# A change to a kernel

A Trainium2 kernel in raw Bass. Each change is traced through the code before it is run; then its result is given, and at the end why.

## The inputs

The reference program's inputs, by name, type and shape:

~~~text
L0_attn_x: float32 [2, 2048, 128]
L0_attn_Wq: float32 [128, 128]
L0_attn_Wk: float32 [128, 128]
L0_attn_Wv: float32 [128, 128]
L0_attn_Wo: float32 [128, 128]
L0_attn_delta: float32 [128]
L0_attn_G1: float32 [128, 64]
L0_attn_G2: float32 [64, 128]
L0_attn_norm_w: float32 [128]
L0_ffn_wqkv: float32 [2, 128, 1536]
L0_ffn_q_scale: float32 [2, 64]
L0_ffn_k_scale: float32 [2, 64]
L0_ffn_wo: float32 [2, 512, 128]
L0_ffn_ln_g: float32 [2, 128]
L0_ffn_ln_b: float32 [2, 128]
L0_ffn_w1: float32 [2, 128, 682]
L0_ffn_b1: float32 [2, 682]
L0_ffn_w2: float32 [2, 341, 128]
L0_ffn_b2: float32 [2, 128]
L0_c: float32 [2, 128]
L0_wmod: float32 [128, 768]
L1_attn_W_A: float32 [16, 128]
L1_attn_W_V: float32 [128, 128]
L1_attn_W_O: float32 [128, 128]
L1_attn_b_O: float32 [128]
L1_ffn_gate_w: float32 [16, 128]
L1_ffn_expert_w: float32 [16, 128, 128]
L1_ffn_expert_b: float32 [16, 128]
L1_c: float32 [2, 128]
L1_wmod: float32 [128, 768]
~~~

## The kernel

This version passes the check below. Parts that the changes do not touch are left out, as marked.

~~~python
from contextlib import ExitStack
from typing import Callable, NamedTuple
import concourse.bass as bass
import numpy as np
from concourse import mybir
F32 = mybir.dt.float32
BF16 = mybir.dt.bfloat16
U32 = mybir.dt.uint32
ALU = mybir.AluOpType
ACT = mybir.ActivationFunctionType
AX_X = mybir.AxisListType.X
P = 128
B, T, E = 2, 2048, 128
NT = T // P
TILES = B * NT
BANK = 512
LN_EPS = 1e-5
RING = 4
# ... lines 19 to 22 left out
MAX_EXP = float(np.exp(20.0))
MAX_SIG = 1e18
DEPTH, WH, WD, WIN = 2, 8, 64, 64
INNER = WH * WD
QK_SCALE = 8.0
NEG = -1e30
HID = int(E * 4 * 2 / 3)
HCH = [(0, 128), (128, 128), (256, HID - 256)]
CH, CD = 16, 8
NE = 16
class Steps:
    def __init__(self, sem, *names):
        self.sem, self.names, self.n = sem, names, 0
# ... lines 36 to 40 left out
    def at(self, name, i):
        if isinstance(i, int):
            i = min(i, TILES - 1)
        return (i + self.base + PRIMED) * len(self.names) + self.names.index(name) + 1
# ... lines 45 to 47 left out
def pipeline(eng, stages, n=TILES):
    lag = max(k for _, k in stages)
    start = -(-lag // RING) * RING
    for s in range(start):
        for f, k in stages:
            if 0 <= s - k:
                f(s - k, (s - k) % RING)
    with eng.Fori(0, (n - start) // RING) as j:
        for u in range(RING):
            for f, k in stages:
                f(j * RING + (start + u - k), (start + u - k) % RING)
    for s in range(n, n + lag):
        for f, k in stages:
            if s - k < n:
                f(s - k, (s - k) % RING)
# ... lines 63 to 66 left out
def row_tiles(ap):
    return ap.rearrange("b (n p) e -> p (b n) e", p=P)
class Core:
    def __init__(self, nc, ctx, inp):
        self.nc, self.ctx, self.inp = nc, ctx, inp
        self.psum = ctx.enter_context(nc.psum_tensor("psum", [P, 8, BANK], F32))
        self.bank = [self.psum[:, k, :] for k in range(8)]
        sb = self.sb(ctx)
# ... lines 75 to 80 stand in the diff
    def sb(self, ctx):
        return lambda name, shape, dt=F32: ctx.enter_context(self.nc.sbuf_tensor(name, shape, dt))
    def steps(self, ctx, name, *names):
        return Steps(ctx.enter_context(self.nc.semaphore(name)), *names)
    def sem(self, ctx, name):
        return ctx.enter_context(self.nc.semaphore(name))
SA, CA, GA, SB, CB, GB = range(6)
def setup(c, load_next):
    nc, inp = c.nc, c.inp
    with ExitStack() as ctx:
        sb = c.sb(ctx)
        cT = sb("cT", [P, 4])
        wmod = sb("wmod", [P, 2, 6 * E])
        ex = sb("ex", [P, 4])
        sig = sb("sig", [P, 4])
        silu = sb("silu", [P, 4])
        lhs = sb("silu_bc", [P, 4, P])
        sign = sb("sign", [P, 2, B, 2, E])
# ... lines 99 to 104 stand in the diff
        with nc.Block() as block:
            @block.sync
            def _(sp):
                for k, name in enumerate(("L0_c", "L1_c")):
                    sp.dma_start(cT[:, 2 * k:2 * k + 2], inp[name].rearrange("b e -> e b")).then_inc(loaded, 16)
                for k, name in enumerate(("L0_wmod", "L1_wmod")):
                    sp.dma_start(wmod[:, k, :], inp[name]).then_inc(loaded, 16)
                sp.dma_start(c.ident[:, :], inp["ident"]).then_inc(loaded, 16)
# ... lines 113 to 117 left out
                inverse(gp)
            @block.scalar
            def _(act):
                act.wait_ge(loaded, 16 * LOADS)
                nc.scalar.activation(ex[:, :], cT[:, :], ACT.Exp, scale=-1.0).then_inc(act_done, 1)
                flat = c.mod[:, :, :, :, :].rearrange("p k b m e -> p (k b) (m e)")
                for r in range(4):
                    act.wait_ge(pe_done, r + 1)
# ... lines 126 to 131 stand in the diff
                dve.wait_ge(act_done, 1)
                nc.vector.tensor_scalar(ex[:, :], ex[:, :], 1.0, None, ALU.add).then_inc(vec, 1)
                dve.wait_ge(vec, 2)
                nc.vector.reciprocal(sig[:, :], ex[:, :]).then_inc(vec, 1)
                dve.wait_ge(vec, 3)
                nc.vector.tensor_tensor(silu[:, :], cT[:, :], sig[:, :], ALU.mult).then_inc(vec, 1)
                dve.wait_ge(vec, 4)
# ... lines 139 to 145 stand in the diff
                    sg = sign[:, r // 2, r % 2, :, :]
                    nc.vector.tensor_scalar(sg, m[:, r, :, 2, :], 0.0, 2.0, ALU.is_ge, ALU.mult).then_inc(vec, 1)
                    mag = m[:, r, :, 2, :]
                    dve.wait_ge(vec, 5 + 5 * r + 2)
                    nc.vector.scalar_tensor_tensor(out=mag, in0=mag, scalar=-1.0, in1=mag, op0=ALU.mult,
                                                   op1=ALU.max).then_inc(vec, 1)
                    dve.wait_ge(vec, 5 + 5 * r + 3)
                    nc.vector.tensor_scalar(mag, mag, 0.25, None, ALU.max).then_inc(vec, 1)
                    dve.wait_ge(vec, 5 + 5 * r + 4)
                    nc.vector.scalar_tensor_tensor(out=m[:, r, :, 2, :], in0=sg, scalar=-1.0,
# ... lines 156 to 161 stand in the diff
                for r in range(4):
# ... lines 163 to 168 stand in the diff
    tmp = sb(f"{tag}_stats_tmp", [P, 3, TILES])
    vec = c.sem(ctx, f"{tag}_stats_vec")
    pool = c.sem(ctx, f"{tag}_stats_pool")
    n, step = TILES, 8
    def on_vector(dve):
        with dve.Fori(0, n // step) as j:
            for u in range(step):
                i = j * step + u
# ... lines 177 to 180 left out
        nc.vector.tensor_tensor(s, me, mo, ALU.add).then_inc(vec, 1)
        nc.vector.tensor_tensor(d, me, mo, ALU.subtract).then_inc(vec, 1)
        nc.vector.tensor_tensor(v, ve, vo, ALU.add).then_inc(vec, 1)
# ... lines 184 to 187 left out
        nc.vector.scalar_tensor_tensor(out=v, in0=d, scalar=E / 4.0, in1=v, op0=ALU.mult,
                                       op1=ALU.add).then_inc(vec, 1)
        dve.wait_ge(vec, n + 6)
        nc.vector.tensor_scalar(v, v, 1.0 / E, LN_EPS, ALU.mult, ALU.add).then_inc(vec, 1)
# ... lines 192 to 196 left out
def normalize(c, st, rows, i):
    c.nc.vector.tensor_scalar(rows, c.x[:, i, :], c.mean[:, bass.ds(i, 1)], c.rstd[:, bass.ds(i, 1)],
                              ALU.subtract, ALU.mult).then_inc(st("norm"), 1)
def modulate(c, eng, st, rows, i, block, shift, scale):
    b = i // NT
    eng.tensor_tensor(rows, rows, c.mod[:, block, b, scale, :], ALU.mult).then_inc(st("scaled"), 1)
    eng.wait_ge(st.sem, st.at("scaled", i))
    eng.tensor_tensor(rows, rows, c.mod[:, block, b, shift, :], ALU.add).then_inc(st("shifted"), 1)
def linear_attention(c):
    nc, inp, bk = c.nc, c.inp, c.bank
# ... lines 207 to 209 left out
    with ExitStack() as ctx:
        sb = c.sb(ctx)
# ... lines 212 to 214 left out
        wog = sb("la_wog", [P, B, E])
# ... lines 216 to 218 left out
        ones = sb("la_ones", [P, P])
        reset = sb("la_reset", [P, TILES])
        state = sb("la_state", [P, P])
        ring = lambda name, *shape: sb("la_" + name, [P, RING, *shape])
        rows, hT, v, g1T, y = (ring(n, P) for n in ("rows", "hT", "v", "g1T", "y"))
        ex = ring("ex", 2, P)
        ln = ring("ln", 2, P)
        sg = ring("sg", 2, P)
        kq = ring("kq", 2, P)
        cum = ring("cum", P)
        last = ring("last", 1)
        dist = ring("dist", NLEV, P)
        dec = ring("dec", NLEV + 1, P)
        qe, ke = ring("qe", NLEV, P), ring("ke", NLEV, P)
        dstart, dend = ring("dstart", P), ring("dend", P)
        qs, kend, kendT = ring("qs", P), ring("kend", P), ring("kendT", P)
        attn = ring("attn", GH, P)
        eg, lg, sgate = ring("eg", E), ring("lg", E), ring("sgate", E)
        og, osq, oT = ring("og", E), ring("osq", E), ring("oT", E)
        ms, rr = ring("ms", GH), ring("rr", GH)
        loaded, pre = c.sem(ctx, "la_loaded"), c.sem(ctx, "la_pre")
        st = lambda name, *names: c.steps(ctx, "la_" + name, *names)
        v_norm, g_norm = st("v_norm", "norm"), st("g_norm", "scaled", "shifted")
        p_h, a_h = st("p_h", "hT"), st("a_h", "hT")
# ... lines 243 to 262 left out
        every = [v_norm, g_norm, p_h, a_h, p_proj, a_proj, v_clip, a_sig, v_kq, g_dist, a_dec, v_qk, g_qk, p_att,
# ... lines 264 to 289 left out
        with nc.Block() as block:
            @block.vector
            def _(dve):
                def norm(i, u):
                    dve.wait_ge(p_h.sem, p_h.at("hT", i - RING))
                    normalize(c, v_norm, rows[:, u, :], i)
                def clip(k, name, bound):
                    def f(i, u):
                        dve.wait_ge(a_proj.sem, a_proj.at(name, i))
                        nc.vector.tensor_scalar_min(ex[:, u, k, :], ex[:, u, k, :], bound).then_inc(v_clip(name), 1)
# ... lines 300 to 313 left out
                def scaled(i, u):
# ... lines 315 to 320 left out
                    def f(i, u):
                        dve.wait_ge(p_att.sem, p_att.at(level_step[k], i))
                        if k:
                            dve.wait_ge(v_att.sem, v_att.at(f"m{k - 1}", i))
                        dve.nop(nofuse=True)
                        nc.vector.copy_predicated(attn[:, u, :, :], rows_bc(masks[:, k, :], GH), level[k])\
                          .then_inc(v_att(f"m{k}"), 1)
# ... lines 328 to 346 left out
                def residual(i, u):
# ... lines 348 to 355 left out
            def _(gp):
# ... lines 357 to 385 left out
                def shift(i, u):
                    gp.wait_ge(v_norm.sem, v_norm.at("norm", i))
                    modulate(c, nc.gpsimd, g_norm, rows[:, u, :], i, 0, SA, CA)
                pipeline(gp, [(inverse_rms, 7), (ends, 4), (distances, 3), (shift, 0)])
            @block.scalar
            def _(act):
                def kend_rows(i, u):
                    act.wait_ge(p_att.sem, p_att.at("gate", i))
                    nc.scalar.activation(kendT[:, u, :], tr[:, 0:P], ACT.Copy).then_inc(a_kend("kendT"), 1)
# ... lines 395 to 402 left out
                def o_columns(i, u):
                    act.wait_ge(p_oT.sem, p_oT.at("oT", i))
                    nc.scalar.activation(oT[:, u, :], tr[:, P:2 * P], ACT.Copy).then_inc(a_oT("oT"), 1)
                def decays(i, u):
                    act.wait_ge(v_kq.sem, v_kq.at("last", i))
                    nc.scalar.activation(dstart[:, u, :], cum[:, u, :], ACT.Exp, scale=-1.0,
                                         bias=reset[:, bass.ds(i, 1)]).then_inc(a_dec("start"), 1)
# ... lines 410 to 418 left out
                def projections(i, u):
# ... lines 420 to 425 left out
                    nc.scalar.activation(y[:, u, :], proj[:, P:2 * P], ACT.Copy).then_inc(a_proj("y"), 1)
                    nc.scalar.activation(v[:, u, :], proj[:, 2 * P:3 * P], ACT.Copy).then_inc(a_proj("v"), 1)
                    nc.scalar.activation(g1T[0:GD, u, :], proj[0:GD, 3 * P:4 * P], ACT.Copy)\
                      .then_inc(a_proj("g1"), 1)
                def sigmoids(i, u):
                    act.wait_ge(v_clip.sem, v_clip.at("exy", i))
                    nc.scalar.activation(ln[:, u, :, :], ex[:, u, :, :], ACT.Ln, bias=1.0).then_inc(a_sig("ln"), 1)
                    act.wait_ge(a_sig.sem, a_sig.at("ln", i))
                    nc.scalar.activation(sg[:, u, :, :], ln[:, u, :, :], ACT.Exp, scale=-1.0).then_inc(a_sig("sg"), 1)
                def gate(i, u):
                    act.wait_ge(v_att.sem, v_att.at("clip", i))
                    nc.scalar.activation(lg[:, u, :], eg[:, u, :], ACT.Ln, bias=1.0).then_inc(a_gate("ln"), 1)
                    act.wait_ge(a_gate.sem, a_gate.at("ln", i))
                    nc.scalar.activation(sgate[:, u, :], lg[:, u, :], ACT.Exp, scale=-1.0).then_inc(a_gate("sg"), 1)
                def h_columns(i, u):
                    act.wait_ge(p_h.sem, p_h.at("hT", i))
                    nc.scalar.activation(hT[:, u, :], small[:, 0:P], ACT.Copy).then_inc(a_h("hT"), 1)
# ... lines 443 to 446 left out
            def _(pe):
# ... lines 448 to 481 left out
                def project(i, u):
                    pe.wait_ge(a_h.sem, a_h.at("hT", i))
# ... lines 484 to 496 left out
                def h_turn(i, u):
                    pe.wait_ge(g_norm.sem, g_norm.at("shifted", i))
                    pe.wait_ge(a_h.sem, a_h.at("hT", i - 1))
                    nc.tensor.transpose(small[:, 0:P], rows[:, u, :], c.ident[:, :]).then_inc(p_h("hT"), 1)
                pipeline(pe, [(project, 2), (h_turn, 1), (output, 6), (o_turn, 7), (o_project, 7), (scores, 5)])
def start_layers(c, y, phases):
    nc = c.nc
    with ExitStack() as ctx:
        normed = c.sem(ctx, "sl_normed")
        statistics, inverse = row_statistics(c, ctx, "sl")
        shifted = [c.sem(ctx, f"sl_shifted{b}") for b in range(B)]
        def modulate_batch(eng, b):
            t = y[:, b * NT:b * NT + NT, :]
            eng.tensor_tensor(t, t, rows_bc(c.mod[:, 0, b, CB, :], NT), ALU.mult).then_inc(shifted[b], 1)
            eng.wait_ge(shifted[b], 1)
            eng.tensor_tensor(t, t, rows_bc(c.mod[:, 0, b, SB, :], NT), ALU.add).then_inc(shifted[b], 1)
            eng.wait_ge(shifted[b], 2)
# ... lines 514 to 527 left out
        with nc.Block() as block:
# ... lines 529 to 542 left out
            def _(gp):
                gp.wait_ge(normed, NT)
                modulate_batch(nc.gpsimd, 1)
def end_layers(c, y):
    nc = c.nc
    with ExitStack() as ctx:
        done = c.sem(ctx, "el_done")
        with nc.Block() as block:
            @block.vector
            def _(dve):
                for b in range(B):
# ... lines 554 to 557 left out
                    nc.vector.tensor_tensor(c.x[:, t, :], c.x[:, t, :], y[:, t, :], ALU.add).then_inc(done, 1)
# ... lines 559 to 565 left out
def windowed_attention(c, y, ctx):
    nc, inp, bk = c.nc, c.inp, c.bank
    sb = c.sb(ctx)
# ... lines 569 to 573 left out
    bias = sb("wa_bias", [P, 2, P], BF16)
    identb = sb("wa_identb", [P, P], BF16)
    keep = sb("wa_keep", [P, TILES + 1])
    ring = lambda name, *shape: sb("wa_" + name, [P, RING, *shape])
    rows, hT = ring("rows", E), ring("hT", P + 1)
# ... lines 579 to 592 left out
    st = lambda name, *names: c.steps(ctx, "wa_" + name, *names)
    g_stage = st("g_stage", "rows")
    p_h, a_h = st("p_h", "hT"), st("a_h", "lo", "hi", "carry")
# ... lines 596 to 604 left out
    v_max = st("v_max", "m0", "nb0", "m1", "nb1")
    a_exp = st("a_exp", *[f"e{h}" for h in (*range(0, WH, 2), *range(1, WH, 2))])
# ... lines 607 to 611 left out
    every = [v_vlo, g_stage, p_h, a_h, p_qkv, a_sq, v_rot, v_ss, g_rot, v_scale, p_turn, a_turn, p_sim, v_max, a_exp,
# ... lines 613 to 642 left out
    def run(l, meanwhile):
# ... lines 644 to 647 left out
        with nc.Block() as block:
# ... lines 649 to 655 left out
                    gp.wait_ge(p_h.sem, p_h.at("hT", i - RING))
                    gp.nop(nofuse=True)
                    nc.gpsimd.tensor_copy(rows[:, u, :], y[:, i, :]).then_inc(g_stage("rows"), 1)
# ... lines 659 to 676 left out
            def _(dve):
# ... lines 678 to 691 left out
                    dve.wait_ge(v_ss.sem, v_ss.at("sum", i))
# ... lines 693 to 697 left out
                def scale(i, u):
# ... lines 699 to 723 left out
                def residual(i, u):
# ... lines 725 to 735 left out
            def _(act):
# ... lines 737 to 748 left out
                def turned(name, dst):
                    def f(i, u):
                        act.wait_ge(p_turn.sem, p_turn.at(name, i))
                        nc.scalar.activation(dst[:, u % 2, :, :].rearrange("p c t -> p (c t)"), turn_bank, ACT.Copy)\
                          .then_inc(a_turn(name), 1)
                        if name == "kT":
                            blocks = turn_bank.rearrange("p (c t) -> p c t", t=P)
                            nc.scalar.activation(kbT[:, u % 2, :, 0:WIN], blocks[:, :, 0:WIN], ACT.Copy)\
                              .then_inc(a_turn("kfT"), 1)
                            nc.scalar.activation(kbT[:, (u + 1) % 2, :, WIN:P], blocks[:, :, WIN:P], ACT.Copy,
                                                 scale=keep[:, bass.ds(i + 1, 1)]).then_inc(a_turn("kbT"), 1)
# ... lines 760 to 765 left out
                def h_columns(i, u):
                    h = E // 2
                    act.wait_ge(p_h.sem, p_h.at("hT", i))
# ... lines 769 to 771 left out
                    nc.scalar.activation(hT[h:P, u, 0:1], hT[h:P, (u - 1) % RING, P:P + 1], ACT.Copy,
                                         scale=keep[h:P, bass.ds(i, 1)]).then_inc(a_h("carry"), 1)
                def exps(r):
                    def f(i, u):
                        act.wait_ge(v_max.sem, v_max.at(f"nb{r}", i))
                        for h in range(r, WH, 2):
                            k = h // 2
                            nc.scalar.activation(pr[:, u % 2, h, :], (even, odd)[r][:, P * k:P * k + P], ACT.Exp,
                                                 bias=nb[:, u, h:h + 1], scale=rq[:, u, h:h + 1],
                                                 accum_out=rs[:, u, h:h + 1]).then_inc(a_exp(f"e{h}"), 1)
# ... lines 782 to 786 left out
            def _(pe):
# ... lines 788 to 820 left out
                def turn_p(r):
                    name, bank = (("even", even), ("odd", odd))[r]
                    def f(i, u):
                        pe.wait_ge(a_exp.sem, a_exp.at(f"e{WH - 2 + r}", i))
                        for k in range(WH // 2):
                            m = nc.tensor.transpose(bank[:, P * k:P * k + P], pr[:, u % 2, 2 * k + r, :],
                                                    c.ident[:, :])
                        m.then_inc(p_pT(name), 1)
# ... lines 829 to 846 left out
                def turn_h(i, u):
                    pe.wait_ge(g_stage.sem, g_stage.at("rows", i))
                    pe.wait_ge(v_y.sem, v_y.at("y", i - 8))
                    pe.wait_ge(a_h.sem, a_h.at("carry", i - 1))
                    nc.tensor.transpose(hw_bank[:, 0:P], rows[:, u, :], c.ident[:, :]).then_inc(p_h("hT"), 1)
# ... lines 852 to 871 left out
def gated_mlp(c, y, ctx):
    nc, inp, bk = c.nc, c.inp, c.bank
    sb = c.sb(ctx)
# ... lines 875 to 879 left out
    ring = lambda name, *shape: sb("ml_" + name, [P, RING, *shape])
    rows, hT, hn, hnT = ring("rows", E), ring("hT", P + 1), ring("hn", E), ring("hnT", P)
# ... lines 882 to 884 left out
    st = lambda name, *names: c.steps(ctx, "ml_" + name, *names)
    g_stage = st("g_stage", "rows")
    p_h, a_h = st("p_h", "hT"), st("a_h", "lo", "hi", "carry")
# ... lines 888 to 892 left out
    p_up = st("p_up", "g", "a")
# ... lines 894 to 896 left out
    every = [g_stage, p_h, a_h, p_back, v_ln, g_ln, v_hn, p_hn, a_hn, p_up, a_gelu, v_mul, p_down, v_y]
# ... lines 898 to 921 left out
        eng.nop(nofuse=True)
    def run(l, meanwhile):
        for s in every:
            s.base = l * TILES
        h_bank, back_bank, hn_bank, g_bank, a_bank, y_bank = bk[0:6]
        with nc.Block() as block:
# ... lines 928 to 931 left out
            def _(gp):
                def stage(i, u):
                    gp.wait_ge(p_h.sem, p_h.at("hT", i - RING))
                    gp.nop(nofuse=True)
                    nc.gpsimd.tensor_copy(rows[:, u, :], y[:, i, :]).then_inc(g_stage("rows"), 1)
# ... lines 937 to 942 left out
            def _(dve):
# ... lines 944 to 956 left out
                def multiply(i, u):
                    dve.wait_ge(p_up.sem, p_up.at("a", i))
                    for k, (_, w) in enumerate(HCH):
                        dve.wait_ge(a_gelu.sem, a_gelu.at(f"g{k}", i))
                        nc.vector.scalar_tensor_tensor(out=mT[0:w, u, k, :], in0=a_bank[0:w, P * k:P * k + P],
                                                       scalar=b1[0:w, 0, k:k + 1], in1=gl[0:w, u, k, :],
                                                       op0=ALU.add, op1=ALU.mult).then_inc(v_mul(f"m{k}"), 1)
                def residual(i, u):
                    dve.wait_ge(p_down.sem, p_down.at("y", i))
                    nc.vector.tensor_tensor(y[:, i, :], y[:, i, :], y_bank[:, 0:E], ALU.add).then_inc(v_y("y"), 1)
# ... lines 967 to 969 left out
            def _(act):
                def h_columns(i, u):
                    h = E // 2
                    act.wait_ge(p_h.sem, p_h.at("hT", i))
                    nc.scalar.activation(hT[0:h, u, 0:P], h_bank[0:h, 0:P], ACT.Copy).then_inc(a_h("lo"), 1)
                    nc.scalar.activation(hT[h:P, u, 1:P + 1], h_bank[h:P, 0:P], ACT.Copy).then_inc(a_h("hi"), 1)
                    act.wait_ge(a_h.sem, a_h.at("hi", i - 1))
                    nc.scalar.activation(hT[h:P, u, 0:1], hT[h:P, (u - 1) % RING, P:P + 1], ACT.Copy,
                                         scale=keep[h:P, bass.ds(i, 1)]).then_inc(a_h("carry"), 1)
                def hn_columns(i, u):
                    act.wait_ge(p_hn.sem, p_hn.at("hnT", i))
                    nc.scalar.activation(hnT[:, u, :], hn_bank[:, 0:P], ACT.Identity, scale=lng[:, 0:1],
                                         bias=lng[:, 1:2]).then_inc(a_hn("hnT"), 1)
                def gelu(i, u):
                    act.wait_ge(p_up.sem, p_up.at("g", i))
                    for k, (_, w) in enumerate(HCH):
                        nc.scalar.activation(gl[0:w, u, k, :], g_bank[0:w, P * k:P * k + P], ACT.Gelu,
                                             bias=b1[0:w, 1, k:k + 1]).then_inc(a_gelu(f"g{k}"), 1)
# ... lines 988 to 991 left out
            def _(pe):
# ... lines 993 to 1004 left out
                def turn_back(i, u):
                    pe.wait_ge(a_h.sem, a_h.at("carry", i))
                    pe.wait_ge(v_hn.sem, v_hn.at("hn", i - 1))
                    nc.tensor.transpose(back_bank[:, 0:P], hT[:, u, 0:P], c.ident[:, :]).then_inc(p_back("h"), 1)
                def turn_h(i, u):
                    pe.wait_ge(g_stage.sem, g_stage.at("rows", i))
                    pe.wait_ge(a_h.sem, a_h.at("carry", i - 1))
                    nc.tensor.transpose(h_bank[:, 0:P], rows[:, u, :], c.ident[:, :]).then_inc(p_h("hT"), 1)
                def up(i, u):
                    pe.wait_ge(a_hn.sem, a_hn.at("hnT", i))
                    for name, bank, off in (("g", g_bank, HID), ("a", a_bank, 0)):
# ... lines 1016 to 1022 left out
                        m.then_inc(p_up(name), 1)
# ... lines 1024 to 1026 left out
def causal_convolution(c):
    nc, inp, bk = c.nc, c.inp, c.bank
    PAIRS = B * CH
    with ExitStack() as ctx:
        sb = c.sb(ctx)
# ... lines 1032 to 1038 left out
        zmax, zneg, zsum, zrec = (sb(f"cv_{n}", [CH, B]) for n in ("zmax", "zneg", "zsum", "zrec"))
        vall, oall = sb("cv_v", [P, B, 2, NT, E]), sb("cv_o", [P, TILES, E])
        ring = lambda name, *shape: sb("cv_" + name, [P, RING, *shape])
        rows, hT, orow, oT = (ring(n, w) for n, w in (("rows", P), ("hT", 2 * P), ("orow", P), ("oT", P)))
# ... lines 1043 to 1047 left out
        st = lambda name, *names: c.steps(ctx, "cv_" + name, *names)
        v_norm, g_norm = st("v_norm", "norm"), st("g_norm", "scaled", "shifted")
        p_h, a_h = st("p_h", "hT"), st("a_h", "hT")
# ... lines 1051 to 1055 left out
        toep_in = [c.sem(ctx, f"cv_toep_in{u}") for u in range(RING)]
# ... lines 1057 to 1089 left out
        with nc.Block() as block:
            @block.vector
            def _(dve):
                def norm(i, u):
                    dve.wait_ge(p_h.sem, p_h.at("hT", i - RING))
# ... lines 1095 to 1097 left out
            def _(gp):
                def shift(i, u):
                    gp.wait_ge(v_norm.sem, v_norm.at("norm", i))
                    modulate(c, nc.gpsimd, g_norm, rows[:, u, :], i, 1, SA, CA)
                pipeline(gp, [(shift, 0)])
            @block.tensor
            def _(pe):
                def turn_h(i, u):
                    pe.wait_ge(g_norm.sem, g_norm.at("shifted", i))
                    pe.wait_ge(a_h.sem, a_h.at("hT", i - 2))
                    nc.tensor.transpose(bk[u % 2][:, 0:P], rows[:, u, :], c.ident[:, :])
                    nc.tensor.matmul(bk[u % 2][:, P:2 * P], rows[:, u, :], flip[:, :], start=True, stop=True)\
                      .then_inc(p_h("hT"), 1)
                def project(i, u):
                    pe.wait_ge(a_h.sem, a_h.at("hT", i))
# ... lines 1113 to 1119 left out
            def _(act):
                def h_columns(i, u):
                    act.wait_ge(p_h.sem, p_h.at("hT", i))
                    nc.scalar.activation(hT[:, u, :], bk[u % 2][:, 0:2 * P], ACT.Copy).then_inc(a_h("hT"), 1)
                def outputs(i, u):
                    act.wait_ge(p_zv.sem, p_zv.at("v", i))
                    zflat = zs[:, :, :].rearrange("h b t -> h (b t)")
                    nc.scalar.activation(zflat[:, bass.ds(i * P, P)], bk[2 + u % 2][0:CH, 0:P], ACT.Copy,
                                         scale=float(CD ** -0.5)).then_inc(a_zv("z"), 1)
# ... lines 1129 to 1132 left out
        with nc.Block() as block:
            @block.scalar
            def _(act):
                for b in range(B):
                    act.wait_ge(vec, 2 * b + 2)
                    nc.scalar.activation(zs[:, b, :], zs[:, b, :], ACT.Exp, bias=zneg[:, b:b + 1],
                                         accum_out=zsum[:, b:b + 1]).then_inc(expo, 1)
            @block.sync
            def _(sp):
                def fetch(s, u):
                    sp.wait_ge(p_conv.sem, p_conv.at("o", s - RING))
# ... lines 1144 to 1146 left out
                for b in range(B):
                    sp.wait_ge(vec, 2 * B + 2 * b + 2)
                    sp.dma_start(zpad[b * CH:b * CH + CH, P:P + T], zs[:, b, :]).then_inc(spread, 16)
                sp.wait_ge(spread, 16 * (B + 1))
                pipeline(sp, [(fetch, 0)], n=PAIRS)
                sp.nop(nofuse=True)
            @block.tensor
            def _(pe):
                def convolve(s, u):
                    pe.wait_ge(toep_in[u], (s // RING) * 16 + 16)
# ... lines 1157 to 1159 left out
                    for m in range(NT):
                        v = vflat[:, bass.ds(b * (2 * NT) + (NT - m), NT), bass.ds(h * CD, CD)]
                        mm = nc.tensor.matmul(bk[u % 2][:, 0:P].rearrange("p (n d) -> p n d", d=CD),
                                              toep[:, u, P * m:P * m + P], v, start=m == 0, stop=m == NT - 1)
                    mm.then_inc(p_conv("o"), 1)
                pipeline(pe, [(convolve, 0)], n=PAIRS)
            @block.vector
            def _(dve):
                def keep(s, u):
                    dve.wait_ge(p_conv.sem, p_conv.at("o", s))
                    b, h = s // CH, s % CH
                    nc.vector.tensor_copy(oall[:, bass.ds(b * NT, NT), bass.ds(h * CD, CD)],
                                          bk[u % 2][:, 0:P].rearrange("p (n d) -> p n d", d=CD))\
                      .then_inc(v_conv("o"), 1)
                for b in range(B):
                    nc.vector.tensor_reduce(zmax[:, b:b + 1], zs[:, b, :], AX_X, ALU.max).then_inc(vec, 1)
                    dve.wait_ge(vec, 2 * b + 1)
                    nc.vector.tensor_scalar(zneg[:, b:b + 1], zmax[:, b:b + 1], -1.0, None, ALU.mult)\
                      .then_inc(vec, 1)
                for b in range(B):
                    dve.wait_ge(expo, b + 1)
                    nc.vector.reciprocal(zrec[:, b:b + 1], zsum[:, b:b + 1]).then_inc(vec, 1)
                    dve.wait_ge(vec, 2 * B + 2 * b + 1)
                    nc.vector.tensor_scalar(zs[:, b, :], zs[:, b, :], zrec[:, b:b + 1], None, ALU.mult)\
                      .then_inc(vec, 1)
                pipeline(dve, [(keep, 0)], n=PAIRS)
        with nc.Block() as block:
            @block.gpsimd
            def _(gp):
                def stage(i, u):
                    gp.wait_ge(p_oT.sem, p_oT.at("oT", i - RING))
                    gp.nop(nofuse=True)
                    nc.gpsimd.tensor_copy(orow[:, u, :], oall[:, i, :]).then_inc(g_o("rows"), 1)
                pipeline(gp, [(stage, 0)])
            @block.tensor
            def _(pe):
                def turn_o(i, u):
                    pe.wait_ge(g_o.sem, g_o.at("rows", i))
                    pe.wait_ge(a_oT.sem, a_oT.at("oT", i - 2))
                    nc.tensor.transpose(bk[u % 2][:, 0:P], orow[:, u, :], c.ident[:, :]).then_inc(p_oT("oT"), 1)
                def project(i, u):
                    pe.wait_ge(a_oT.sem, a_oT.at("oT", i))
                    pe.wait_ge(v_x.sem, v_x.at("x", i - 2))
                    nc.tensor.matmul(bk[2 + u % 2][:, 0:P], oT[:, u, :], wog[:, i // NT, :], start=True, stop=True)\
                      .then_inc(p_wo("wo"), 1)
                pipeline(pe, [(turn_o, 0), (project, 1)])
            @block.scalar
            def _(act):
                def o_columns(i, u):
                    act.wait_ge(p_oT.sem, p_oT.at("oT", i))
                    nc.scalar.activation(oT[:, u, :], bk[u % 2][:, 0:P], ACT.Copy).then_inc(a_oT("oT"), 1)
                pipeline(act, [(o_columns, 0)])
            @block.vector
            def _(dve):
                def residual(i, u):
                    x = c.x[:, i, :]
                    nc.vector.tensor_tensor(x, x, bog[:, i // NT, :], ALU.add).then_inc(v_x("bias"), 1)
                    dve.wait_ge(v_x.sem, v_x.at("bias", i))
                    dve.wait_ge(p_wo.sem, p_wo.at("wo", i))
                    nc.vector.tensor_tensor(x, x, bk[2 + u % 2][:, 0:P], ALU.add).then_inc(v_x("x"), 1)
                pipeline(dve, [(residual, 1)])
def experts(c, out_ap):
    nc, inp, bk = c.nc, c.inp, c.bank
    with ExitStack() as ctx:
        sb = c.sb(ctx)
        w_in = sb("ex_w_in", [P, NE, E])
        wT = sb("ex_wT", [P, NE * E])
# ... lines 1227 to 1254 stand in the diff
            def _(sp):
                sp.dma_start(w_in[...], inp["L1_ffn_expert_w"].rearrange("e d h -> d e h")).then_inc(loaded, 16)
                sp.dma_start(gate_in[...], inp["L1_ffn_gate_w"]).then_inc(loaded, 16)
# ... lines 1258 to 1270 stand in the diff
                statistics(dve)
                dve.wait_ge(loaded, 64)
                src = b_in[...]
                for k in range(3):
                    nc.vector.tensor_copy(b_parts[:, k, :], src).then_inc(pre, 1)
                    if k < 2:
                        dve.wait_ge(pre, 2 * k + 1)
                        nc.vector.tensor_tensor(b_rest[:, k, :], src, b_parts[:, k, :], ALU.subtract)\
# ... lines 1279 to 1282 left out
            def _(pe):
                pe.wait_ge(loaded, 64)
                for e in range(NE):
# ... lines 1286 to 1288 left out
                nc.tensor.transpose(bk[4][:, 0:NE], gate_in[...], c.ident[0:NE, 0:NE]).then_inc(turned, 1)
            @block.scalar
            def _(act):
                for k in range(NE // 4):
                    act.wait_ge(turned, k + 1)
                    nc.scalar.activation(wT[:, BANK * k:BANK * k + BANK], bk[k], ACT.Copy).then_inc(copied, 1)
                act.wait_ge(turned, NE // 4 + 1)
                nc.scalar.activation(gateT[...], bk[4][:, 0:NE], ACT.Copy).then_inc(copied, 1)
        h_bank, gate_bank = bk[6], bk[7]
        with nc.Block() as block:
            @block.vector
            def _(dve):
# ... lines 1301 to 1372 stand in the diff
                      .then_inc(g_out("gated"), 1)
# ... lines 1374 to 1389 stand in the diff
                    readers = [(v_relu, "y0"), (a_relu, "e7"), (a_relu, "e11"), (a_relu, "e15")]
                    for k, (reader, name) in enumerate(readers):
                        pe.wait_ge(reader.sem, reader.at(name, i - 1))
                        brow = b_rows[:, 4 * k:4 * k + 4, :].rearrange("p e f -> p (e f)")
                        nc.tensor.matmul(bk[k], ones[:, :], brow, start=True, stop=False)
                        nc.tensor.matmul(bk[k], hT[:, u, :], wT[:, BANK * k:BANK * k + BANK], start=False,
                                         stop=True).then_inc(p_up(f"bank{k}"), 1)
                pipeline(pe, [(turn_h, 1), (gate, 2), (up, 3)])
            @block.scalar
# ... lines 1399 to 1411 stand in the diff
                        nc.scalar.activation(yw[:, u % 2, e, :], bk[e // 4][:, P * (e % 4):P * (e % 4) + P], ACT.Relu,
                                             scale=w[:, u, e:e + 1]).then_inc(a_relu(f"e{e}"), 1)
                nc.scalar.preload_act_table_set("natural_log_exp_and_others")
                pipeline(act, [(relu, 4), (h_columns, 1), (gate_exp, 2)])
            @block.sync
            def _(sp):
                def write(i, u):
                    sp.wait_ge(g_out.sem, g_out.at("x", i))
# ... lines 1420 to 1423 left out
                sp.nop(nofuse=True)
def adaln_program(nc, inp, out):
    with ExitStack() as ctx:
        ctx.enter_context(nc.allow_non_contiguous_dma(reason="weight vectors as columns"))
        c = Core(nc, ctx, inp)
        linear_attention(c)
        with ExitStack() as scope:
# ... lines 1431 to 1434 left out
            def load_next(sp, l):
                attn.load_layer(sp, (l + 1) % DEPTH)
                attn.wait_layer(sp, l + 1)
                sp.nop(nofuse=True)
# ... lines 1439 to 1446 left out
def shape_constants():
# ... lines 1448 to 1454 left out
    reset[:, ::NT] = -200.0
    keep = np.ones((P, TILES + 1), np.float32)
    keep[:, ::NT] = 0.0
    q, k = np.arange(WIN)[:, None], np.arange(WIN)[None, :]
    own, before, none = np.where(k <= q, 0.0, NEG), np.where(k >= q, 0.0, NEG), np.full((WIN, WIN), NEG)
    tile = np.block([[own, before], [before, own]])
    first = np.block([[own, none], [before, own]])
    bias = np.stack([first, tile], 1).astype(np.float32)
    f32 = np.float32
    half = np.arange(0, WD, 2, dtype=f32)
    t = np.arange(T, dtype=f32)
    freq = t[:, None] * (f32(1) / np.power(f32(10000), half / f32(WD)))[None, :]
    base = ((half + f32(0.4 * WD)) / f32(1.4 * WD)).astype(np.float64)
    scale = base[None, :] ** ((t - T // 2) / f32(WIN // 2))[:, None].astype(np.float64)
    cos, sin = np.cos(freq.astype(np.float64)), np.sin(freq.astype(np.float64))
    tabs = [np.concatenate(p, 1) for p in ((cos * scale, cos * scale), (-sin * scale, sin * scale),
                                           (cos / scale, cos / scale), (-sin / scale, sin / scale))]
    rot = np.stack(tabs).astype(f32).reshape(4, NT, P, WD).transpose(2, 0, 1, 3)
    eye = np.eye(P, dtype=f32)
    return {"ident": eye, "level_masks": masks, "batch_reset": reset,
            "batch_keep": keep, "window_bias": bias, "rotations": rot, "flip": np.ascontiguousarray(eye[::-1]),
            "expert_numbers": np.tile(np.arange(NE, dtype=f32), (P, 1))}
# ... lines 1477 to 1494 left out
~~~

## The check

Each version is built for the chip and then run in the instruction-level simulator with its race detector on. The run must end, and the outputs must be finite and agree with the reference within bounds. A version can fail by a data race, a semaphore race, a deadlock, NaN or inf, wrong values, a read of memory that it has not written, or a refusal by the build. The simulator fills memory that was never written with NaN and refuses most reads of bytes that still belong to an earlier tile.

## Change 1, to the kernel above

~~~diff
--- before.py
+++ after.py
@@ -75,6 +75,7 @@
         self.x = sb("x_rows", [P, TILES, E])
         self.ident = sb("ident", [P, P])
         self.mod = sb("mod", [P, 2, B, 6, E])
+        self.mod_cols = sb("mod_cols", [P, 2, 6, B])
         self.mean = sb("mean", [P, TILES])
         self.rstd = sb("rstd", [P, TILES])
         self.minus_half = sb("minus_half", [P, TILES])
@@ -99,6 +100,7 @@
         loaded, x_loaded = c.sem(ctx, "setup_loaded"), c.sem(ctx, "setup_x_loaded")
         act_done = c.sem(ctx, "setup_act")
         vec = c.sem(ctx, "setup_vec")
+        cols = c.sem(ctx, "setup_cols")
         pe_done = c.sem(ctx, "setup_pe")
         statistics, inverse = row_statistics(c, ctx, "setup")
         LOADS = 5
@@ -126,6 +128,9 @@
                     for h, (lo, hi) in enumerate(((0, 512), (512, 768))):
                         nc.scalar.activation(flat[:, r, lo:hi], c.bank[2 * r + h][:, 0:hi - lo], ACT.Copy)\
                           .then_inc(act_done, 1)
+                act.wait_ge(pe_done, 5)
+                nc.scalar.activation(c.mod_cols[...].rearrange("p k m b -> p (k m b)"), c.bank[7][:, 256:256 + 24],
+                                     ACT.Copy).then_inc(act_done, 1)
             @block.vector
             def _(dve):
                 nc.vector.memset(c.minus_half[:, :], -0.5).then_inc(vec, 1)
@@ -139,7 +144,10 @@
                 nc.vector.tensor_copy(lhs[:, :, :], cols_bc(silu[:, :], P)).then_inc(vec, 1)
                 dve.wait_ge(x_loaded, 16)
                 statistics(dve)
-                dve.wait_ge(act_done, 9)
+                dve.wait_ge(act_done, 10)
+                for m in (CA, CB):
+                    nc.vector.tensor_scalar(c.mod_cols[:, :, m, :], c.mod_cols[:, :, m, :], 1.0, None, ALU.add)\
+                      .then_inc(cols, 1)
                 m = c.mod[:, :, :, :, :].rearrange("p k b (s m) e -> p (k b) s m e", s=2)
                 for r in range(4):
                     nc.vector.tensor_scalar(m[:, r, :, 1, :], m[:, r, :, 1, :], 1.0, None, ALU.add).then_inc(vec, 1)
@@ -156,6 +164,7 @@
                                                    in1=m[:, r, :, 2, :], op0=ALU.add,
                                                    op1=ALU.mult).then_inc(vec, 1)
                 dve.wait_ge(vec, 25)
+                dve.wait_ge(cols, 2)
             @block.tensor
             def _(pe):
                 pe.wait_ge(vec, 5)
@@ -163,6 +172,13 @@
                     nc.tensor.matmul(c.bank[2 * r][:, :], lhs[:, r, :], wmod[:, r // 2, 0:512], start=True, stop=True)
                     nc.tensor.matmul(c.bank[2 * r + 1][:, 0:256], lhs[:, r, :], wmod[:, r // 2, 512:768],
                                      start=True, stop=True).then_inc(pe_done, 1)
+                pe.wait_ge(act_done, 9)
+                for k in range(2):
+                    for m in range(6):
+                        at = 256 + (6 * k + m) * B
+                        mm = nc.tensor.matmul(c.bank[7][:, at:at + B], wmod[:, k, m * E:m * E + E],
+                                              silu[:, 2 * k:2 * k + B], start=True, stop=True)
+                mm.then_inc(pe_done, 1)
 def row_statistics(c, ctx, tag):
     nc, sb = c.nc, c.sb(ctx)
     st = sb(f"{tag}_stats", [P, TILES, 6])
@@ -1227,28 +1243,29 @@
         gate_in, gateT = sb("ex_gate_in", [NE, E]), sb("ex_gateT", [P, NE])
         b_in, b_rest = sb("ex_b_in", [NE, E]), sb("ex_b_rest", [NE, 2, E])
         b_parts = sb("ex_b_parts", [NE, 3, E], BF16)
-        b_rows = sb("ex_b_rows", [3, NE, E], BF16)
-        ones = sb("ex_ones", [3, P], BF16)
+        b_rows = sb("ex_b_rows", [P, NE, E], BF16)
+        ones = sb("ex_ones", [P, P], BF16)
         iota = sb("ex_iota", [P, NE])
         ring = lambda name, *shape: sb("ex_" + name, [P, RING, *shape])
         rows, hT, total = ring("rows", P), ring("hT", P), ring("total", P)
-        zmax, zneg, zsum, zrec = (ring(n, 1) for n in ("zmax", "zneg", "zsum", "zrec"))
-        prob, top, topf, sel, w = ring("prob", NE), ring("top", 8), ring("topf", 8), ring("sel", NE), ring("w", NE)
+        zneg, zsum, zrec = (ring(n, 1) for n in ("zneg", "zsum", "zrec"))
+        prob, top, topf, sel, w = ring("prob", NE), ring("top", 8), ring("topf", 2), ring("sel", NE), ring("w", NE)
         topi = ctx.enter_context(nc.sbuf_tensor("ex_topi", [P, RING, 8], U32))
         yw = sb("ex_yw", [P, 2, NE, E])
         loaded, turned, pre = c.sem(ctx, "ex_loaded"), c.sem(ctx, "ex_turned"), c.sem(ctx, "ex_pre")
+        filled = c.sem(ctx, "ex_filled")
         copied, moved, stored = c.sem(ctx, "ex_copied"), c.sem(ctx, "ex_moved"), c.sem(ctx, "ex_stored")
         st = lambda name, *names: c.steps(ctx, "ex_" + name, *names)
-        v_norm, g_norm = st("v_norm", "norm"), st("g_norm", "scaled", "shifted")
+        v_norm = st("v_norm", "norm")
         p_h, a_h = st("p_h", "hT"), st("a_h", "hT")
         p_gate = st("p_gate", "logits")
-        v_max, a_exp = st("v_max", "max", "neg"), st("a_exp", "exp")
-        v_top = st("v_top", "rec", "prob", "top", "idx", "float", "first", "both", "w")
+        v_top = st("v_top", "top", "neg", "idx", "float", "first", "both")
+        a_exp = st("a_exp", "exp")
+        v_w = st("v_w", "rec", "w")
         p_up = st("p_up", *[f"bank{k}" for k in range(4)])
         v_relu, a_relu = st("v_relu", "y0"), st("a_relu", *[f"e{e}" for e in range(NE // 4, NE)])
-        v_out, g_out = st("v_out", "low", "sum"), st("g_out", "gated", "x")
-        every = [v_norm, p_h, a_h, p_gate, v_max, a_exp, v_top, p_up, v_relu, a_relu, v_out, g_norm,
-                 g_out]
+        v_out, g_out = st("v_out", "s8", "s4", "s2", "sum"), st("g_out", "gated", "x")
+        every = [v_norm, p_h, a_h, p_gate, a_exp, v_top, v_w, p_up, v_relu, a_relu, v_out, g_out]
         statistics, inverse = row_statistics(c, ctx, "ex")
         with nc.Block() as block:
             @block.sync
@@ -1258,13 +1275,17 @@
                 sp.dma_start(b_in[...], inp["L1_ffn_expert_b"]).then_inc(loaded, 16)
                 sp.dma_start(iota[...], inp["expert_numbers"]).then_inc(loaded, 16)
                 sp.wait_ge(pre, 5)
+                sp.wait_ge(filled, 2)
                 for k in range(3):
                     sp.dma_start(b_rows[k:k + 1, :, :], b_parts[:, k, :]).then_inc(moved, 16)
                 sp.wait_ge(moved, 48)
             @block.gpsimd
             def _(gp):
                 prime(gp, every)
-                nc.gpsimd.memset(ones[...], 1.0)
+                nc.gpsimd.memset(ones[...], 0.0).then_inc(filled, 1)
+                nc.gpsimd.memset(b_rows[...], 0.0).then_inc(filled, 1)
+                gp.wait_ge(filled, 2)
+                nc.gpsimd.memset(ones[0:3, :], 1.0).then_inc(filled, 1)
                 inverse(gp)
             @block.vector
             def _(dve):
@@ -1301,72 +1322,68 @@
                 def norm(i, u):
                     dve.wait_ge(p_h.sem, p_h.at("hT", i - RING))
                     normalize(c, v_norm, rows[:, u, :], i)
-                def gate_max(i, u):
+                def largest(i, u):
                     dve.wait_ge(p_gate.sem, p_gate.at("logits", i))
-                    nc.vector.tensor_reduce(zmax[:, u, :], gate_bank[:, 0:NE], AX_X, ALU.max)\
-                      .then_inc(v_max("max"), 1)
+                    dve.nop(nofuse=True)
+                    nc.vector.max(top[:, u, :], gate_bank[:, 0:NE]).then_inc(v_top("top"), 1)
                 def gate_neg(i, u):
-                    dve.wait_ge(v_max.sem, v_max.at("max", i))
-                    nc.vector.tensor_scalar(zneg[:, u, :], zmax[:, u, :], -1.0, None, ALU.mult)\
-                      .then_inc(v_max("neg"), 1)
-                def after(name, i):
-                    dve.wait_ge(v_top.sem, v_top.at(name, i))
-                def reciprocal(i, u):
-                    dve.wait_ge(a_exp.sem, a_exp.at("exp", i))
-                    nc.vector.reciprocal(zrec[:, u, :], zsum[:, u, :]).then_inc(v_top("rec"), 1)
-                def softmax(i, u):
-                    after("rec", i)
-                    nc.vector.tensor_scalar(prob[:, u, :], prob[:, u, :], zrec[:, u, :], None, ALU.mult)\
-                      .then_inc(v_top("prob"), 1)
-                def top_values(i, u):
-                    after("prob", i)
+                    dve.wait_ge(v_top.sem, v_top.at("top", i))
+                    nc.vector.tensor_scalar(zneg[:, u, :], top[:, u, 0:1], -1.0, None, ALU.mult)\
+                      .then_inc(v_top("neg"), 1)
+                def top_indices(i, u):
                     dve.nop(nofuse=True)
-                    nc.vector.max(top[:, u, :], prob[:, u, :]).then_inc(v_top("top"), 1)
-                def top_indices(i, u):
-                    after("top", i)
-                    dve.nop(nofuse=True)
-                    nc.vector.max_index(topi[:, u, :], top[:, u, :], prob[:, u, :]).then_inc(v_top("idx"), 1)
+                    nc.vector.max_index(topi[:, u, :], top[:, u, :], gate_bank[:, 0:NE]).then_inc(v_top("idx"), 1)
                 def indices_float(i, u):
-                    after("idx", i)
-                    nc.vector.tensor_copy(topf[:, u, :], topi[:, u, :]).then_inc(v_top("float"), 1)
+                    dve.wait_ge(v_top.sem, v_top.at("idx", i))
+                    nc.vector.tensor_copy(topf[:, u, :], topi[:, u, 0:2]).then_inc(v_top("float"), 1)
                 def is_first(i, u):
-                    after("float", i)
+                    dve.wait_ge(v_top.sem, v_top.at("float", i))
                     nc.vector.tensor_scalar(sel[:, u, :], iota[:, :], topf[:, u, 0:1], None, ALU.is_equal)\
                       .then_inc(v_top("first"), 1)
                 def is_either(i, u):
-                    after("first", i)
+                    dve.wait_ge(v_top.sem, v_top.at("first", i))
                     nc.vector.scalar_tensor_tensor(out=sel[:, u, :], in0=iota[:, :], scalar=topf[:, u, 1:2],
                                                    in1=sel[:, u, :], op0=ALU.is_equal, op1=ALU.add)\
                       .then_inc(v_top("both"), 1)
+                def reciprocal(i, u):
+                    dve.wait_ge(a_exp.sem, a_exp.at("exp", i))
+                    nc.vector.reciprocal(zrec[:, u, :], zsum[:, u, :]).then_inc(v_w("rec"), 1)
                 def chosen_weights(i, u):
-                    after("both", i)
-                    nc.vector.tensor_tensor(w[:, u, :], prob[:, u, :], sel[:, u, :], ALU.mult)\
-                      .then_inc(v_top("w"), 1)
+                    dve.wait_ge(v_w.sem, v_w.at("rec", i))
+                    dve.wait_ge(v_top.sem, v_top.at("both", i))
+                    nc.vector.scalar_tensor_tensor(out=w[:, u, :], in0=prob[:, u, :], scalar=zrec[:, u, :],
+                                                   in1=sel[:, u, :], op0=ALU.mult, op1=ALU.mult)\
+                      .then_inc(v_w("w"), 1)
                 def relu(i, u):
-                    dve.wait_ge(v_top.sem, v_top.at("w", i))
+                    dve.wait_ge(v_w.sem, v_w.at("w", i))
                     dve.wait_ge(v_out.sem, v_out.at("sum", i - 2))
                     dve.wait_ge(p_up.sem, p_up.at("bank0", i))
                     n = NE // 4
                     nc.vector.scalar_tensor_tensor(
                         out=yw[:, u % 2, 0:n, :], in0=bk[0].rearrange("p (e f) -> p e f", f=E), scalar=0.0,
                         in1=cols_bc(w[:, u, 0:n], E), op0=ALU.max, op1=ALU.mult).then_inc(v_relu("y0"), 1)
-                def total_of(half):
-                    f = slice(half * (E // 2), half * (E // 2) + E // 2)
-                    return lambda i, u: sum_of(i, u, half, f)
-                def sum_of(i, u, half, f):
-                    dve.wait_ge(a_relu.sem, a_relu.at(f"e{NE - 1}", i))
-                    dve.wait_ge(v_relu.sem, v_relu.at("y0", i))
-                    dve.wait_ge(g_out.sem, g_out.at("x", i - RING))
-                    nc.vector.tensor_reduce(total[:, u, f], yw[:, u % 2, :, f].rearrange("p e f -> p f e"), AX_X,
-                                            ALU.add).then_inc(v_out(("low", "sum")[half]), 1)
-                pipeline(dve, [(relu, 4), (reciprocal, 3), (norm, 0), (softmax, 3), (gate_max, 2), (top_values, 3),
-                               (gate_neg, 2), (top_indices, 3), (total_of(0), 5), (indices_float, 3),
-                               (total_of(1), 5), (is_first, 3), (is_either, 3), (chosen_weights, 3)])
+                def halves(name, n, before):
+                    def f(i, u):
+                        if before is None:
+                            dve.wait_ge(a_relu.sem, a_relu.at(f"e{NE - 1}", i))
+                            dve.wait_ge(v_relu.sem, v_relu.at("y0", i))
+                        else:
+                            dve.wait_ge(v_out.sem, v_out.at(before, i))
+                        y = yw[:, u % 2, :, :]
+                        if n > 1:
+                            nc.vector.tensor_tensor(y[:, 0:n, :], y[:, 0:n, :], y[:, n:2 * n, :], ALU.add)\
+                              .then_inc(v_out(name), 1)
+                        else:
+                            dve.wait_ge(g_out.sem, g_out.at("x", i - RING))
+                            nc.vector.tensor_tensor(total[:, u, :], y[:, 0, :], y[:, 1, :], ALU.add)\
+                              .then_inc(v_out(name), 1)
+                    return f
+                pipeline(dve, [(relu, 4), (reciprocal, 3), (norm, 0), (chosen_weights, 3), (largest, 2),
+                               (halves("s8", 8, None), 5), (gate_neg, 2), (top_indices, 2),
+                               (halves("s4", 4, "s8"), 5), (indices_float, 2), (is_first, 2),
+                               (halves("s2", 2, "s4"), 5), (is_either, 2), (halves("sum", 1, "s2"), 5)])
             @block.gpsimd
             def _(gp):
-                def shift(i, u):
-                    gp.wait_ge(v_norm.sem, v_norm.at("norm", i))
-                    modulate(c, nc.gpsimd, g_norm, rows[:, u, :], i, 1, SB, CB)
                 def residual(i, u):
                     gp.wait_ge(v_out.sem, v_out.at("sum", i))
                     nc.gpsimd.tensor_tensor(total[:, u, :], total[:, u, :], c.mod[:, 1, i // NT, GB, :], ALU.mult)\
@@ -1374,16 +1391,17 @@
                     gp.wait_ge(g_out.sem, g_out.at("gated", i))
                     nc.gpsimd.tensor_tensor(c.x[:, i, :], c.x[:, i, :], total[:, u, :], ALU.add)\
                       .then_inc(g_out("x"), 1)
-                pipeline(gp, [(shift, 0), (residual, 5)])
+                pipeline(gp, [(residual, 5)])
             @block.tensor
             def _(pe):
                 def turn_h(i, u):
-                    pe.wait_ge(g_norm.sem, g_norm.at("shifted", i))
+                    pe.wait_ge(v_norm.sem, v_norm.at("norm", i))
                     pe.wait_ge(a_h.sem, a_h.at("hT", i - 1))
                     nc.tensor.transpose(h_bank[:, 0:P], rows[:, u, :], c.ident[:, :]).then_inc(p_h("hT"), 1)
                 def gate(i, u):
                     pe.wait_ge(a_h.sem, a_h.at("hT", i))
                     pe.wait_ge(a_exp.sem, a_exp.at("exp", i - 1))
+                    pe.wait_ge(v_top.sem, v_top.at("idx", i - 1))
                     nc.tensor.matmul(gate_bank[:, 0:NE], hT[:, u, :], gateT[:, :], start=True, stop=True)\
                       .then_inc(p_gate("logits"), 1)
                 def up(i, u):
@@ -1399,13 +1417,15 @@
             def _(act):
                 def h_columns(i, u):
                     act.wait_ge(p_h.sem, p_h.at("hT", i))
-                    nc.scalar.activation(hT[:, u, :], h_bank[:, 0:P], ACT.Copy).then_inc(a_h("hT"), 1)
+                    nc.scalar.activation(hT[:, u, :], h_bank[:, 0:P], ACT.Identity,
+                                         scale=c.mod_cols[:, 1, CB, bass.ds(i // NT, 1)],
+                                         bias=c.mod_cols[:, 1, SB, bass.ds(i // NT, 1)]).then_inc(a_h("hT"), 1)
                 def gate_exp(i, u):
-                    act.wait_ge(v_max.sem, v_max.at("neg", i))
+                    act.wait_ge(v_top.sem, v_top.at("neg", i))
                     nc.scalar.activation(prob[:, u, :], gate_bank[:, 0:NE], ACT.Exp, bias=zneg[:, u, :],
                                          accum_out=zsum[:, u, :]).then_inc(a_exp("exp"), 1)
                 def relu(i, u):
-                    act.wait_ge(v_top.sem, v_top.at("w", i))
+                    act.wait_ge(v_w.sem, v_w.at("w", i))
                     act.wait_ge(v_out.sem, v_out.at("sum", i - 2))
                     for e in range(NE // 4, NE):
                         act.wait_ge(p_up.sem, p_up.at(f"bank{e // 4}", i))
~~~

### Trace

1. The hunks, in order:
 - Core: `mod_cols` [P,2,6,B], 96 bytes per partition.
 - setup: semaphore `cols`. ACT copies `c.bank[7][:, 256:280]` on `pe_done` 5. DVE waits `act_done` 10, adds 1 to slices CA and CB, and waits `cols` 2 at the end. PE adds 24 columns in bank 7 after `act_done` 9.
 - experts buffers: `b_rows` and `ones` grow to 128 partitions, `topf` shrinks to 2, `zmax` goes; `filled` and `v_w` are added; `v_max` and `g_norm` go.
 - Fill: SP waits `filled` 2; Pool runs three memsets.
 - DVE: top-2 from logits in bank 7, weights in one instruction, sum by halving.
 - Pool: `shift` removed. PE: waits changed. ACT: modulation inside `h_columns`, two waits renamed.

2. setup, PE side. Does bank 7 collide with ACT's evacuation? Row r=3 uses `c.bank[7]` columns 0:256. `act_done` gets 1 from Exp and 8 from copies, so `pe.wait_ge(act_done, 9)` means that every copy has completed. ACT reaches those copies with `pe_done` 4, so there is no cycle. `silu` is complete at `vec` 4, and PE already waited for 5, whose copy waited for 4.

3. Layout. Offset is `256 + (6 * k + m) * B`: k=0,m=0 gives 256; k=0,m=4 gives 264; k=1,m=5 gives 278, ending at 280. The destination flattens as `(k m b)`, with the same index. Stationary `wmod[:, k, m*E:...]` gives output partitions e; moving `silu[:, 2k:2k+2]` gives b, matching r=2k+b. Each matmul has its own `start=True` and nothing accumulates, so clearing the bank's bits costs nothing.

4. ACT copies after `pe_done` 5, counted on the last matmul; the Trainium skill (TensorE page) states that matmuls complete in program order. `act_done` becomes 10, DVE waits 10, then adds 1 to CA=1 and CB=4. In `mod`, `(s m)` with index 1 is the scale at positions 1 and 4: the same two. The two adds touch disjoint bytes, and `cols` 2 closes the block. The loop name `m` is rebound before its next use.

5. Fill. Can the DMA into `b_rows` be overwritten by the memset? SP waits `filled` 2, which requires both full memsets; the third is issued only after `gp.wait_ge(filled, 2)`, so it cannot supply one of those two counts. Rows 3 to 127 are zero in both operands, hence the K=128 product equals the old K=3 one, with no unwritten rows. `ones[0:3, :]` is read one block later.

6. Step order. `v_top` names top, neg, idx, float, first, both; the DVE list has largest, gate_neg, top_indices, indices_float, is_first, is_either, all lag 2, in that order. `v_w` rec, w: both lag 3, in order. `v_out` s8, s4, s2, sum: all lag 5, in order. `every` includes `v_w`, so its waits are primed like the others. No printed line still names `v_max` or `g_norm`.

7. Top-2 data. `max_index` lacks a wait of its own; `gate_neg`, earlier on DVE, already waited `v_top.at("top", i)`. `topi[:, u, 0:2]` matches `topf` of width 2. Softmax is monotone, so the top two logits are the same experts. `w = prob * zrec * sel` equals the old value; it waits both `rec` and `both`.

8. Gate bank. PE's `gate(i)` waits `a_exp` exp i-1 and `v_top` idx i-1, so neither reader is overwritten. Question: are ACT's `gate_exp` and DVE's `max_index` ordered with each other? ACT is released by "neg"; DVE issues `max_index` directly after it. Nothing orders them, and both read bank 7, columns 0:16, every tile. Neither writes, so no bytes can differ by order. The Trainium skill (PSUM page) does, however, count reads against reads as a collision on the chip. Whether the race detector counts two reads is not printed. This remains the open risk.

9. Modulation. `h_columns` writes `h*scale + bias` with partition e, columns `mod_cols[:, 1, CB, b]` and SB, b = i // NT: tile 0 and 15 give 0, tile 16 and 31 give 1. That equals the removed `shift` after transposition. ScalarE takes [P,1] scale and bias. With `shift` gone, `turn_h` waits `v_norm` norm directly; `norm` still waits `p_h` i-RING before reusing `rows`.

10. Ring reuse. `w` slot for i+4 is written in DVE slot i+7; s8(i) in slot i+5 waited `a_relu` e15 of i, after ACT's reads. `prob` i+4 is written by ACT after neg i+4 (DVE slot i+6), following chosen_weights(i) in slot i+3. `zneg` and `zsum` close by reciprocal(i), which waits exp i.

11. Halving. s8 adds experts 8..15 into 0..7, s4 4..7 into 0..3, s2 2..3 into 0..1, sum 0+1 into `total`; each waits the previous one. The first waits e15 and y0. `yw` of parity u%2 is rewritten at i+2 only after `sum` i, and `total` waits `g_out` x i-4.

12. Deadlock. In slot s, PE gate(s-2) needs idx(s-3) from DVE slot s-1 and exp(s-3) from ACT slot s-1. DVE largest(s-2) needs that gate, and s8(s-5) needs ACT relu(s-5) of slot s-1, which needs `sum` s-7 of slot s-2. All edges go back or forward along one slot without a cycle. Trip 0 and the tail behave alike through primed counts.

13. Weighing. Values, slots and counts close. The riskiest new write is the PE columns in bank 7, closed by `pe.wait_ge(act_done, 9)`. The one unordered pair is two reads of the gate bank, which changes no value; a detector that treats reads as bank conflicts would report it as a race. A pass is the likelier forecast, with that reservation.

Verdict before the run: it passes the check (chance of passing: 62 in 100).

### Result

The version failed with a data race.

~~~text
PsumBankConflict: PSUM bank conflict (core 0): Activation READ(psum) and the earlier DVE READ(psum) both use PSUM bank 7, partitions 0-31, and nothing orders them: the earlier instruction is DVE instruction #2690 and engine Activation is only synchronized with DVE instructions through #2689.
Prior Instruction I-11669 : DVE MaxIndex out=[dt.uint32@ex_topi_set:[[32, 128], [1, 8]]] in=[dt.float32@ex_top_set:[[32, 128], [1, 8]], dt.float32@psum_set+3584:[[4096, 128], [1, 16]]]  update:S[ex_v_top]++1
Current Instruction I-12702 : ACT Activation wait:S[ex_v_top]>=50 out=[dt.float32@ex_prob_set:[[64, 128], [1, 16]], dt.float32@ex_zsum_set:[[4, 128], [1, 1]]] in=[dt.float32@psum_set+3584:[[4096, 128], [1, 16]], dt.float32@ex_zneg_set:[[4, 128], [1, 1]], 1, 0] func=ActivationFunctionType.Exp  update:S[ex_a_exp]++1
~~~

## Trying a fix

Step 8 found this. DVE #2690, the `MaxIndex` of `top_indices`, and ACT's `Exp` in `gate_exp` read bank 7. The Activation's wait `ex_v_top` >= 50 is 6 * 8 + 2, the "neg" step, which orders DVE only through #2689. The wait has to name "idx".

~~~diff
--- before.py
+++ after.py
@@ -1422,5 +1422,5 @@
                                          bias=c.mod_cols[:, 1, SB, bass.ds(i // NT, 1)]).then_inc(a_h("hT"), 1)
                 def gate_exp(i, u):
-                    act.wait_ge(v_top.sem, v_top.at("neg", i))
+                    act.wait_ge(v_top.sem, v_top.at("idx", i))
                     nc.scalar.activation(prob[:, u, :], gate_bank[:, 0:NE], ACT.Exp, bias=zneg[:, u, :],
                                          accum_out=zsum[:, u, :]).then_inc(a_exp("exp"), 1)
~~~

"idx" is the third of six steps, so the wait shown becomes 51 and covers #2690 as well as `zneg`. DVE issues `max_index` without waiting for that tile's `exp`, so no cycle arises. The next `largest` reads after PE's `gate`, which waits for `exp` of the tile before. No memory is added. The remaining risk is a second fault hidden behind this one, in the new halving or modulation; the counts there close on paper. Chance of passing: 88 in 100.

The patched version passed the check.

The run confirms that waiting for "idx" orders the two reads and that the check reports no further fault; the patched version was not run on a chip. It cures the fault. The try's "The wait has to name "idx"" is too strict: a wait in `top_indices` for `exp` of the same tile, ahead of `max_index`, would order the two reads as well, the other way round. The patch gives up the freedom of `gate_exp` to run beside `max_index` of the same tile, which is the overlap that had to go. PE's wait on `v_top.at("idx", i - 1)` in `gate` is now implied by its `exp` wait and could stay.

## Why change 1 failed

Two engines that use one PSUM bank and quadrant need an order, reads against reads included; the result shows this, and so does the Trainium skill (PSUM page). Before the change DVE read the gate bank once per tile, in `gate_max`, ahead of "neg", and the top-2 instructions read `prob` in SBUF. On trn2 the skill reports that ScalarE-read with VectorE-read raises `PSUM_COLLISION` and that colliding readers mostly get wrong data; the failing version would risk both whenever the two reads overlap in time.

The trace in hindsight. Step 8 found the exact pair and left the detector's view open. Its argument "Neither writes, so no bytes can differ by order" misses the hazard: by the page it cites, colliding readers mostly get wrong data when they overlap, whichever comes first. The result reports the unordered pair of reads as a data race. Step 13 repeated the slip as "changes no value" and forecast a pass. Step 6's "No printed line still names `v_max` or `g_norm`" holds only within `experts`: `windowed_attention` still names its own `v_max`, and `linear_attention` and `causal_convolution` their own `g_norm`. That had no part in the fault. Step 7 checked that `max_index` comes after "top", but only for its own operands. Step 10's slot count holds, and in the patched version it holds with "idx" in place of "neg", since both fall in the same DVE slot.

To carry over. When a change adds or moves a read of a PSUM bank that another engine also uses, check that waits, direct or through other engines, or a barrier that drains both, order every pair of the two engines' accesses to the same bank and quadrant, one way or the other, even if both only read. Where the order runs through a release, as here, the increment waited for must come with or after the last access on the releasing engine.
